# A change to a kernel

A Trainium2 kernel in Tile. Each change is traced through the code before it is run; then its result is given, and at the end why.

## The inputs

The reference program's inputs, by name, type and shape:

~~~text
L0_attn_x: float32 [8, 1024, 256]
L0_attn_Wq: float32 [16, 256, 64]
L0_attn_Wk: float32 [16, 256, 64]
L0_attn_Wv: float32 [16, 256, 64]
L0_attn_Wp: float32 [1024, 256]
L0_attn_bp: float32 [256]
L0_attn_rel_table: float32 [33, 16]
L0_ffn_W_r: float32 [256, 256]
L0_ffn_W_k: float32 [256, 256]
L0_ffn_W_v: float32 [256, 256]
L0_ffn_mu_r: float32 [256]
L0_ffn_mu_k: float32 [256]
~~~

## The kernel

This version passes the check below.

~~~python
from contextlib import ExitStack
import concourse.bass as bass
import concourse.tile as tile
from concourse import mybir
from concourse.masks import make_identity
from concourse._compat import with_exitstack
F32 = mybir.dt.float32
AF = mybir.ActivationFunctionType
ALU = mybir.AluOpType
AX = mybir.AxisListType
PSUM = bass.MemoryType.PSUM
EPS = 1e-5
MAX_REL = 16
MASKED = -1e30
ORDER = (7, 1, 6, 0, 5, 3, 4, 2)
@with_exitstack
def tile_attn_ffn_block(
    ctx: ExitStack,
    tc: tile.TileContext,
    x: bass.AP,
    Wq: bass.AP,
    Wk: bass.AP,
    Wv: bass.AP,
    Wp: bass.AP,
    bp: bass.AP,
    rel_table: bass.AP,
    W_r: bass.AP,
    W_k: bass.AP,
    W_v: bass.AP,
    mu_r: bass.AP,
    mu_k: bass.AP,
    out: bass.AP,
):
    nc = tc.nc
    B, T, C = x.shape
    H, _, D = Wq.shape
    P = 128
    NT = T // P
    NC = C // P
    NPAIR = H // 2
    NCP = NT // 2
    CT = 2 * P
    HB = 512
    BW = P + MAX_REL
    WL = P - 1 + BW
    QD = 32
    NQ = P // QD
    QSCALE = D**-0.5
    assert (NT, NC) == (8, 2)
    const = ctx.enter_context(tc.tile_pool(name="const", bufs=1))
    ctx.enter_context(tc.manual_schedule())
    ident = const.tile([P, P], F32, name="ident")
    make_identity(nc, ident)
    wp_sb = const.tile([P, NPAIR, C], F32, name="wp_sb")
    wrT = const.tile([P, NC, C], F32, name="wrT")
    wkT = const.tile([P, NC, C], F32, name="wkT")
    wvT = const.tile([P, NC, C], F32, name="wvT")
    bp_bc = const.tile([P, C], F32, name="bp_bc")
    mu = const.tile([P, 2, NC], F32, name="mu")
    onem = const.tile([P, 2, NC], F32, name="onem")
    bm = const.tile([P, H, BW], F32, name="bm")
    mhalf = const.tile([P, 2], F32, name="mhalf")
    nc.gpsimd.memset(mhalf, -0.5)
    dram = ctx.enter_context(tc.tile_pool(name="dram", bufs=1, space=bass.MemoryType.DRAM))
    ps_l = ctx.enter_context(tc.tile_pool(name="ps_l", bufs=1, space=PSUM))
    ps_h = ctx.enter_context(tc.tile_pool(name="ps_h", bufs=1, space=PSUM))
    ps_m = ctx.enter_context(tc.tile_pool(name="ps_m", bufs=2, space=PSUM))
    small = ctx.enter_context(tc.tile_pool(name="small", bufs=4))
    ins = ctx.enter_context(tc.tile_pool(name="ins", bufs=2))
    acts = ctx.enter_context(tc.tile_pool(name="acts", bufs=2))
    def pm_tile(name):
        return ps_m.tile([P, HB], F32, tag="pm", name=name)
    def load_rows(b, c, what):
        t = ins.tile(
            [P, 2, C], F32, tag=what, name=f"{what}_{b}_{c}", bufs=2 if what == "xin" else 1
        )
        nc.sync.dma_start(
            t, x[b, c * CT : (c + 1) * CT, :].rearrange("(n p) c -> p n c", p=P)
        )
        return t
    def load_weights(pr):
        res = []
        for name, w in (("wq", Wq), ("wk", Wk)):
            t = ins.tile([P, NC, P], F32, tag=name, name=f"{name}_{pr}")
            for cc in range(NC):
                nc.sync.dma_start(
                    t[:, cc, :].rearrange("p (h d) -> p h d", d=D),
                    w[2 * pr : 2 * pr + 2, cc * P : (cc + 1) * P, :].rearrange("h p d -> p h d"),
                )
            res.append(t)
        t = ins.tile([P, 2, NC, D], F32, tag="wv", name=f"wv_{pr}")
        nc.sync.dma_start(
            t.rearrange("p h c d -> p (h c) d"),
            Wv[2 * pr : 2 * pr + 2].rearrange("h (c p) d -> p (h c) d", p=P),
        )
        res.append(t)
        return res
    def norm_stats(src, what):
        st = small.tile([P, 2, 6], F32, tag="st", name=f"st_{what}")
        mv = small.tile([P, 2, 2], F32, tag="mv", name=f"mv_{what}")
        for i in range(2):
            nc.vector.bn_stats(st[:, i, :], src[:, i, :])
            nc.vector.bn_aggr(mv[:, i, :], st[:, i, :])
        ve = small.tile([P, 2], F32, tag="ve", name=f"ve_{what}")
        nc.vector.tensor_scalar(ve, mv[:, :, 1], EPS, None, ALU.add)
        rs = small.tile([P, 2], F32, tag="rs", name=f"rs_{what}")
        nc.gpsimd.tensor_tensor(rs, ve, mhalf, ALU.pow)
        nb = small.tile([P, 2], F32, tag="nb", name=f"nb_{what}")
        nc.vector.scalar_tensor_tensor(nb, mv[:, :, 0], -1.0, rs, ALU.mult, ALU.mult)
        return rs, nb
    def normed(dst, src, rn):
        rs, nb = rn
        for i in range(2):
            nc.gpsimd.tensor_scalar(
                dst[:, i, :], src[:, i, :], rs[:, i : i + 1], nb[:, i : i + 1], ALU.mult, ALU.add
            )
    def turned(dst, src, what):
        pm = pm_tile(f"pm_t_{what}")
        pmv = pm.rearrange("p (c t) -> p c t", c=NC)
        for k in range(2):
            for cc in range(NC):
                nc.tensor.transpose(
                    pmv[:, cc, k * P : (k + 1) * P], src[:, k, cc * P : (cc + 1) * P], ident
                )
        nc.scalar.copy(dst, pmv)
    first_rows = [load_rows(0, c, "xin") for c in range(2)]
    first_w = load_weights(0)
    with tc.tile_pool(name="prep", bufs=1) as prep:
        tab = prep.tile([P, MAX_REL + 1, H], F32, name="tab")
        nc.scalar.dma_start(
            tab.rearrange("p k h -> p (k h)"),
            rel_table[0 : MAX_REL + 1, :].rearrange("k h -> (k h)").partition_broadcast(P),
        )
        raws = []
        for src in (W_r, W_k, W_v):
            raw = prep.tile([P, NC, C], F32, tag="raw", name="raw", bufs=3)
            nc.scalar.dma_start(raw, src.rearrange("(k p) c -> p k c", p=P))
            raws.append(raw)
        nc.scalar.dma_start(bp_bc, bp.partition_broadcast(P))
        for i, m in enumerate((mu_r, mu_k)):
            nc.scalar.dma_start(mu[:, i, :], m.rearrange("(k p) -> p k", p=P))
        line = prep.tile([P, H, WL], F32, name="line")
        nc.gpsimd.memset(line[:, :, 0:P], 0.0)
        nc.gpsimd.memset(line[:, :, P + MAX_REL : WL], MASKED)
        nc.vector.tensor_tensor(
            line[:, :, P : P + MAX_REL],
            tab[:, 1 : MAX_REL + 1, :].rearrange("p k h -> p h k"),
            tab[:, 0:1, :].rearrange("p k h -> p h k").to_broadcast([P, H, MAX_REL]),
            ALU.subtract,
        )
        skew = dram.tile([P, H * WL], F32, name="skew")
        nc.sync.dma_start(skew, line.rearrange("p h w -> p (h w)"))
        moved = bass.AP(
            tensor=skew.tensor,
            offset=skew.offset + P - 1,
            ap=[[H * WL - 1, P], [WL, H], [1, BW]],
        )
        nc.sync.dma_start(bm, moved)
        nc.vector.tensor_scalar(onem, mu, -1.0, 1.0, ALU.mult, ALU.add)
        for raw, dst, scale in zip(raws, (wrT, wkT, wvT), (1.0, 1.0, 0.5)):
            pm = pm_tile("pm_w")
            pmv = pm.rearrange("p (c t) -> p c t", c=NC)
            for cc in range(NC):
                for dd in range(NC):
                    nc.tensor.transpose(
                        pmv[:, cc, dd * P : (dd + 1) * P], raw[:, dd, cc * P : (cc + 1) * P], ident
                    )
            nc.scalar.mul(dst, pmv, scale)
    nc.sync.dma_start(wp_sb, Wp.rearrange("(k p) c -> p k c", p=P))
    turnp = ctx.enter_context(tc.tile_pool(name="turnp", bufs=1))
    turn_l = turnp.tile([P, NT, NQ, 2, 2, QD], F32, name="turn_l")
    nc.vector.memset(turn_l[:, NT - 1, :, 0, :, :], 0.0)
    def stages_in(b, halves):
        for c in range(NCP):
            box = {}
            def s0(c=c, box=box):
                box["x"] = first_rows[c] if b == 0 and c < 2 else load_rows(b, c, "xin")
            def s1(c=c, box=box):
                box["rn"] = norm_stats(box["x"], f"in_{b}_{c}")
            def s2(c=c, box=box):
                xn = acts.tile([P, 2, C], F32, tag="xn", name=f"xn_in_{b}_{c}")
                normed(xn, box["x"], box["rn"])
                box["xn"] = xn
            def s3(c=c, box=box):
                if c % 2 == 0:
                    halves.append(
                        acts.tile([P, NC, HB], F32, tag=f"xnT{c // 2}", name=f"xnT_{b}_{c // 2}")
                    )
                o = (c % 2) * CT
                turned(halves[c // 2][:, :, o : o + CT], box["xn"], f"in_{b}_{c}")
            yield from (s0, s1, s2, s3)
    def stages_out(b, c, oT, ys):
        box = {}
        def s0():
            box["x"] = load_rows(b, c, "xre")
            box["ao"] = acts.tile([P, 2, C], F32, tag="ao", name=f"ao_{b}_{c}")
        def mm(k):
            def go():
                pm = pm_tile(f"pm_p_{b}_{c}_{k}")
                for pr in range(NPAIR):
                    nc.tensor.matmul(
                        pm[:, :C],
                        oT[pr, c][:, k * P : (k + 1) * P],
                        wp_sb[:, pr, :],
                        start=(pr == 0),
                        stop=(pr == NPAIR - 1),
                    )
                nc.vector.tensor_tensor(box["ao"][:, k, :], pm[:, :C], bp_bc, ALU.add)
            return go
        def s3():
            box["rn"] = norm_stats(box["ao"], f"ao_{b}_{c}")
        def s4():
            y = acts.tile([P, 2, C], F32, tag=f"y{c}", name=f"y_{b}_{c}", bufs=1)
            normed(y, box["ao"], box["rn"])
            nc.gpsimd.tensor_tensor(y, y, box["x"], ALU.add)
            ys[c] = y
        return [s0, mm(0), mm(1), s3, s4]
    def stages_ffn(b, c, ys, carry):
        box = {}
        def s0():
            box["rn"] = norm_stats(ys[c], f"y_{b}_{c}")
        def s1():
            box["yn"] = acts.tile([P, 2, C], F32, tag="xn", name=f"yn_{b}_{c}")
            normed(box["yn"], ys[c], box["rn"])
        def s2():
            ynT = acts.tile([P, NC, CT + 1], F32, tag="ynT", name=f"ynT_{b}_{c}", bufs=1)
            if c == 0:
                nc.gpsimd.memset(ynT[:, :, 0], 0.0)
            else:
                nc.gpsimd.tensor_copy(ynT[:, :, 0], carry[0])
            turned(ynT[:, :, 1 : CT + 1], box["yn"], f"y_{b}_{c}")
            if c + 1 < NCP:
                carry[:] = [small.tile([P, NC], F32, tag="carry", name=f"carry_{b}_{c}")]
                nc.gpsimd.tensor_copy(carry[0], ynT[:, :, CT])
            box["ynT"] = ynT
        def mix(w, name):
            def go():
                ynT = box["ynT"]
                t = acts.tile([P, NC, CT], F32, tag=name, name=f"{name}_{b}_{c}", bufs=1)
                for cc in range(NC):
                    nc.scalar.mul(t[:, cc, :], ynT[:, cc, 0:CT], onem[:, w, cc : cc + 1])
                    nc.vector.scalar_tensor_tensor(
                        t[:, cc, :],
                        ynT[:, cc, 1 : CT + 1],
                        mu[:, w, cc : cc + 1],
                        t[:, cc, :],
                        ALU.mult,
                        ALU.add,
                    )
                box[name] = t
            return go
        def keys():
            pm = pm_tile(f"pm_k_{b}_{c}")
            pmv = pm.rearrange("p (k f) -> p k f", k=2)
            for dd in range(NC):
                for cc in range(NC):
                    nc.tensor.matmul(
                        pmv[:, dd, :],
                        wkT[:, cc, dd * P : (dd + 1) * P],
                        box["xk"][:, cc, :],
                        start=(cc == 0),
                        stop=(cc == NC - 1),
                    )
            ka = acts.tile([P, NC, CT], F32, tag="ka", name=f"ka_{b}_{c}", bufs=1)
            nc.scalar.activation(ka, pmv, AF.Relu)
            nc.gpsimd.tensor_tensor(ka, ka, ka, ALU.mult)
            box["ka"] = ka
        def second(lhs, w, what):
            pm = pm_tile(f"pm_{what}_{b}_{c}")
            pmv = pm.rearrange("p (k f) -> p k f", k=2)
            for kk in range(2):
                for cc in range(NC):
                    nc.tensor.matmul(
                        pmv[:, kk, :],
                        lhs[:, cc, kk * P : (kk + 1) * P],
                        w[:, cc, :],
                        start=(cc == 0),
                        stop=(cc == NC - 1),
                    )
            return pmv
        def gate():
            r = acts.tile([P, 2, C], F32, tag="r", name=f"r_{b}_{c}", bufs=1)
            nc.scalar.activation(r, second(box["xr"], wrT, "r"), AF.Tanh, scale=0.5)
            box["r"] = r
        def values():
            f = acts.tile([P, 2, C], F32, tag="ao", name=f"f_{b}_{c}")
            nc.vector.scalar_tensor_tensor(
                f, box["r"], 1.0, second(box["ka"], wvT, "v"), ALU.add, ALU.mult
            )
            box["f"] = f
        def s8():
            box["rn2"] = norm_stats(box["f"], f"f_{b}_{c}")
        def s9():
            f = box["f"]
            normed(f, f, box["rn2"])
            nc.gpsimd.tensor_tensor(f, f, ys[c], ALU.add)
            nc.sync.dma_start(
                out[b, c * CT : (c + 1) * CT, :].rearrange("(n p) c -> p n c", p=P), f
            )
        return [s0, s1, s2, mix(1, "xk"), mix(0, "xr"), keys, gate, values, s8, s9]
    def project(b, pr, name, w, g, half, dst, scale):
        pm = pm_tile(f"pm_{name}_{b}_{pr}_{g}")
        for cc in range(NC):
            nc.tensor.matmul(
                pm, w[:, cc, :], half[:, cc, :], start=(cc == 0), stop=(cc == NC - 1)
            )
        nc.scalar.mul(dst[:, g * HB : (g + 1) * HB], pm, scale)
    def project_v(b, pr, w, g, half, v):
        pm = pm_tile(f"pm_v_{b}_{pr}_{g}")
        pmv = pm.rearrange("p (k f) -> p k f", f=P)
        for k in range(NT // 2):
            for cc in range(NC):
                nc.tensor.matmul(
                    pmv[:, k, :],
                    half[:, cc, k * P : (k + 1) * P],
                    w[:, :, cc, :],
                    start=(cc == 0),
                    stop=(cc == NC - 1),
                )
        nc.scalar.copy(v[:, g * NT // 2 : (g + 1) * NT // 2, :], pmv)
    def scores(st, tb):
        n = (tb + 1) * P
        pool, size, tag = (ps_l, T, "sl") if n > HB else (ps_h, HB, "sh")
        s = pool.tile([P, 2, size], F32, tag=tag, name=f"s_{st['what']}_{tb}")
        for c0 in range(0, n, HB):
            c1 = min(n, c0 + HB)
            for hh in range(2):
                rows = slice(hh * D, (hh + 1) * D)
                nc.tensor.matmul(
                    s[:, hh, c0:c1],
                    st["q"][rows, tb * P : (tb + 1) * P],
                    st["k"][rows, c0:c1],
                    start=True,
                    stop=True,
                )
        return s
    def attend(st, k, o):
        pm = pm_tile(f"pm_o_{st['what']}_{k}")
        d = st["d"][k]
        long = 2 * k + 2 > NT // 2
        for jt in range(2 * k + 2):
            for hh in range(2):
                rows = slice(hh * D, (hh + 1) * D)
                if not long:
                    t0 = 0 if jt <= 2 * k else 1
                    dst = pm[rows, t0 * P : CT].rearrange("p (t j) -> p t j", j=P)
                    src = d[:, jt, t0:2, hh, :]
                elif jt <= 2 * k:
                    dst = pm[rows, :CT].rearrange("p (g j) -> p g j", j=QD)
                    src = d[:, jt, :, :, hh, :].rearrange("p q t j -> p (q t) j")
                else:
                    dst = pm[rows, :CT].rearrange("p (q t j) -> p q t j", t=2, j=QD)[:, :, 1, :]
                    src = d[:, jt, :, 1, hh, :]
                nc.tensor.matmul(
                    dst,
                    st["v"][:, jt, rows],
                    src,
                    start=(jt == 0),
                    stop=(jt == 2 * k + 1),
                )
        if long:
            nc.scalar.copy(
                o.rearrange("p (t q j) -> p t q j", t=2, j=QD),
                pm[:, :CT].rearrange("p (q t j) -> p t q j", t=2, j=QD),
            )
        else:
            nc.scalar.copy(o, pm[:, :CT])
    units = [(b, pr) for b in range(B) for pr in range(NPAIR)]
    NU = len(units)
    xnT = {b: [] for b in range(B)}
    oT = {b: {} for b in range(B)}
    ys = {b: {} for b in range(B)}
    state = {}
    weights = {0: first_w}
    def unit(u):
        if u not in state:
            b, pr = units[u]
            state[u] = {
                "what": f"{b}_{pr}",
                "q": acts.tile([P, T], F32, tag="q", name=f"q_{b}_{pr}"),
                "k": acts.tile([P, T], F32, tag="k", name=f"k_{b}_{pr}"),
                "v": acts.tile([P, NT, P], F32, tag="v", name=f"v_{b}_{pr}"),
                "d": {},
            }
        return state[u]
    def do_qk(u, name, g):
        if u < NU:
            b, pr = units[u]
            i, scale = {"q": (0, QSCALE), "k": (1, 1.0)}[name]
            project(b, pr, name, weights[u][i], g, xnT[b][g], unit(u)[name], scale)
    def do_v(u, g):
        b, pr = units[u]
        project_v(b, pr, weights[u][2], g, xnT[b][g], unit(u)["v"])
    def do_av(u, k):
        if u >= 0:
            b, pr = units[u]
            o = acts.tile([P, CT], F32, tag=f"oT{k}", name=f"oT_{b}_{pr}_{k}", bufs=NPAIR + 1)
            attend(state[u], k, o)
            oT[b][pr, k] = o
    def soft_a(u, tb, s):
        n = (tb + 1) * P
        w = min(n, BW)
        pr = units[u][1]
        nc.vector.tensor_tensor(
            s[:, :, n - w : n], s[:, :, n - w : n], bm[:, 2 * pr : 2 * pr + 2, BW - w :], ALU.add
        )
        nmax = small.tile([P, 2], F32, tag="nmax", name=f"nmax_{u}_{tb}")
        nc.vector.tensor_reduce(nmax, s[:, :, :n], AX.X, ALU.max, negate=True)
        tot = small.tile([P, 2], F32, tag="tot", name=f"tot_{u}_{tb}")
        return {"u": u, "tb": tb, "s": s, "nmax": nmax, "tot": tot, "p": []}
    def soft_exp(z, hh):
        n = (z["tb"] + 1) * P
        size, tag = (T, "pl") if n > HB else (HB, "ph")
        p = acts.tile([P, size], F32, tag=tag, name=f"p_{z['u']}_{z['tb']}_{hh}", bufs=3)
        nc.scalar.activation(
            p[:, :n],
            z["s"][:, hh, :n],
            AF.Exp,
            bias=z["nmax"][:, hh : hh + 1],
            scale=1.0,
            accum_out=z["tot"][:, hh : hh + 1],
        )
        z["p"].append(p)
    def soft_scale(z):
        n = (z["tb"] + 1) * P
        rcp = small.tile([P, 2], F32, tag="rcp", name=f"rcp_{z['u']}_{z['tb']}")
        nc.vector.reciprocal(rcp, z["tot"])
        for hh in range(2):
            p = z["p"][hh]
            nc.gpsimd.tensor_scalar(
                p[:, :n], p[:, :n], rcp[:, hh : hh + 1], 1.0, ALU.mult, ALU.mult
            )
    def turn_long(z, hh):
        tb = z["tb"]
        n = (tb + 1) * P
        nc.vector.transpose(
            turn_l[:, : tb + 1, :, tb % 2, hh, :].rearrange("p a r j -> p (a r) j"),
            z["p"][hh][:, :n].rearrange("p (a j) -> p a j", j=QD),
        )
    def shuffle(u, k):
        nj = 2 * k + 2
        d = turnp.tile([P, NT, NQ, 2, 2, QD], F32, tag="dl", name=f"d_{u}_{k}")
        for r in range(NQ):
            for q in range(NQ):
                nc.sync.dma_start(
                    d[r * QD : (r + 1) * QD, :nj, q, :, :, :].rearrange("p a t h j -> p a (t h j)"),
                    turn_l[q * QD : (q + 1) * QD, :nj, r, :, :, :].rearrange(
                        "p a t h j -> p a (t h j)"
                    ),
                )
        state[u]["d"][k] = d
    def turn_short(z):
        tb, u = z["tb"], z["u"]
        k, m = tb // 2, tb + 1
        if tb % 2:
            state[u]["d"][k] = turnp.tile(
                [P, NT // 2, 2, 2, P], F32, tag="dh", name=f"d_{u}_{k}"
            )
        d = state[u]["d"][k]
        both = 2 * m * P <= HB
        for hh in range(2):
            if hh == 0 or not both:
                pm = pm_tile(f"pm_x_{u}_{tb}_{hh}")
                pmv = pm.rearrange("p (a j) -> p a j", j=P)
            o = hh * m if both else 0
            for j in range(m):
                nc.tensor.transpose(pmv[:, o + j, :], z["p"][hh][:, j * P : (j + 1) * P], ident)
            if not both:
                nc.scalar.copy(d[:, :m, tb % 2, hh, :], pmv[:, :m, :])
        if both:
            nc.scalar.copy(
                d[:, :m, tb % 2, :, :], pmv[:, : 2 * m, :].rearrange("p (h a) j -> p a h j", h=2)
            )
    steps = [(u, tb) for u in range(NU) for tb in ORDER]
    def run_all(stages):
        for s in stages:
            s()
    run_all(stages_in(0, xnT[0]))
    for name in "kq":
        for g in range(2):
            do_qk(0, name, g)
    out_q, ffn_q, in_q, carry = [], [], [], []
    started = [False] * B
    live = {}
    live[0] = scores(unit(0), ORDER[0])
    soft = {}
    for i in range(len(steps) + 2):
        u, it = divmod(i, NT)
        b = min(u, NU - 1) // NPAIR
        pr = u % NPAIR
        if i + 1 < len(steps):
            nu, ntb = steps[i + 1]
            live[i + 1] = scores(unit(nu), ntb)
        fill = []
        if it == 0 and u < NU:
            fill = [lambda: do_v(u, 0)]
            if u + 1 < NU:
                weights[u + 1] = load_weights(units[u + 1][1])
            if pr == 0 and b + 1 < B:
                in_q = list(stages_in(b + 1, xnT[b + 1]))
        elif it == 1 and u < NU:
            fill = [lambda: do_v(u, 1)]
        elif it == 2:
            fill = [lambda: do_av(u - 1, 2)]
        elif it == 3:
            fill = [lambda: do_av(u - 1, 1)]
        elif it == 4:
            fill = [lambda: do_qk(u + 1, "k", 0), lambda: do_qk(u + 1, "q", 1)]
        elif it == 5:
            fill = [lambda: do_qk(u + 1, "k", 1)]
        elif it == 6:
            fill = [lambda: do_av(u, 3), lambda: do_qk(u + 1, "q", 0)]
        elif it == 7:
            fill = [lambda: do_av(u, 0)]
        if fill:
            fill[0]()
        if i < len(steps):
            soft[i] = soft_a(*steps[i], live.pop(i))
            soft_exp(soft[i], 0)
        for f in fill[1:]:
            f()
        if i < len(steps):
            soft_exp(soft[i], 1)
        if 0 <= i - 1 < len(steps):
            soft_scale(soft[i - 1])
        if i - 2 >= 0:
            z = soft.pop(i - 2)
            if z["tb"] >= NT // 2:
                for hh in range(2):
                    turn_long(z, hh)
                if z["tb"] % 2 == 0:
                    shuffle(z["u"], z["tb"] // 2)
            else:
                turn_short(z)
        done = None
        if it in (6, 7) and pr == NPAIR - 1 and u < NU:
            done = (b, 3 if it == 6 else 0)
        elif it in (2, 3) and pr == 0 and u > 0 and u < NU:
            done = (b - 1, 2 if it == 2 else 1)
        if ffn_q and it != 6:
            ffn_q.pop(0)()
        if out_q:
            out_q.pop(0)()
            if 0 in ys[turn_of] and not ffn_q and not started[turn_of]:
                started[turn_of] = True
                for c in range(NCP):
                    ffn_q += stages_ffn(turn_of, c, ys[turn_of], carry)
        if done:
            turn_of = done[0]
            out_q += stages_out(*done, oT[done[0]], ys[done[0]])
        if in_q and it % 2 == 1:
            in_q.pop(0)()
        if u < NU and it == 3 and pr == NPAIR - 1:
            run_all(in_q)
            in_q = []
    run_all(out_q)
    b = B - 1
    for k in (2, 1):
        do_av(NU - 1, k)
    for k in (2, 1):
        run_all(stages_out(b, k, oT[b], ys[b]))
    for c in [] if started[b] else range(NCP):
        run_all(stages_ffn(b, c, ys[b], carry))
    run_all(ffn_q)
_INS = [
    "L0_attn_x",
    "L0_attn_Wq",
    "L0_attn_Wk",
    "L0_attn_Wv",
    "L0_attn_Wp",
    "L0_attn_bp",
    "L0_attn_rel_table",
    "L0_ffn_W_r",
    "L0_ffn_W_k",
    "L0_ffn_W_v",
    "L0_ffn_mu_r",
    "L0_ffn_mu_k",
]
_OUTS = [((8, 1024, 256), "float32")]
def kernel(**inputs):
    import numpy as _np
    import concourse.bacc as _bacc
    import concourse.tile as _tile
    from concourse import mybir as _mybir
    from concourse.bass_utils import run_bass_kernel_spmd as _run
    nc = _bacc.Bacc("TRN2", target_bir_lowering=False, num_devices=1)
    arrays, args = {}, []
    for name in _INS:
        a = _np.ascontiguousarray(inputs[name])
        arrays[f"in_{name}_dram"] = a
        args.append(nc.dram_tensor(f"in_{name}_dram", a.shape, _mybir.dt.from_np(a.dtype), kind="ExternalInput").ap())
    for i, (shape, dtype) in enumerate(_OUTS):
        dt = _mybir.dt.from_np(_np.dtype(dtype))
        args.append(nc.dram_tensor(f"out_{i}_dram", shape, dt, kind="ExternalOutput").ap())
    with _tile.TileContext(nc) as tc:
        tile_attn_ffn_block(tc, *args)
    r = _run(nc, [arrays], core_ids=[0])
    got = tuple(r.results[0][f"out_{i}_dram"] for i in range(len(_OUTS)))
    return got[0]
~~~

## The check

Each version is built for the chip and then run in the instruction-level simulator with its race detector on. The run must end, and the outputs must be finite and agree with the reference within bounds. A version can fail by a data race, a semaphore race, a deadlock, NaN or inf, wrong values, a read of memory that it has not written, or a refusal by the build. The simulator fills memory that was never written with NaN and refuses most reads of bytes that still belong to an earlier tile. Tile gives a tile its slot at its first write; tiles of one tag take their slots in the order in which the code first writes them, while other ready work may be reordered; a deadlock over slots is found when the kernel is built.

## Change 1, to the kernel above

~~~diff
--- before.py
+++ after.py
@@ -78,38 +78,42 @@
             t, x[b, c * CT : (c + 1) * CT, :].rearrange("(n p) c -> p n c", p=P)
         )
         return t
-    def load_weights(pr):
+    def load_wqk(pr):
         res = []
         for name, w in (("wq", Wq), ("wk", Wk)):
-            t = ins.tile([P, NC, P], F32, tag=name, name=f"{name}_{pr}")
+            t = ins.tile([P, NC, P], F32, tag=name, name=f"{name}_{pr}", bufs=1)
             for cc in range(NC):
                 nc.sync.dma_start(
                     t[:, cc, :].rearrange("p (h d) -> p h d", d=D),
                     w[2 * pr : 2 * pr + 2, cc * P : (cc + 1) * P, :].rearrange("h p d -> p h d"),
                 )
             res.append(t)
-        t = ins.tile([P, 2, NC, D], F32, tag="wv", name=f"wv_{pr}")
+        return res
+    def load_wv(pr):
+        t = ins.tile([P, 2, NC, D], F32, tag="wv", name=f"wv_{pr}", bufs=1)
         nc.sync.dma_start(
             t.rearrange("p h c d -> p (h c) d"),
             Wv[2 * pr : 2 * pr + 2].rearrange("h (c p) d -> p (h c) d", p=P),
         )
-        res.append(t)
-        return res
+        return [t]
     def norm_stats(src, what):
         st = small.tile([P, 2, 6], F32, tag="st", name=f"st_{what}")
         mv = small.tile([P, 2, 2], F32, tag="mv", name=f"mv_{what}")
         for i in range(2):
             nc.vector.bn_stats(st[:, i, :], src[:, i, :])
+        for i in range(2):
             nc.vector.bn_aggr(mv[:, i, :], st[:, i, :])
         ve = small.tile([P, 2], F32, tag="ve", name=f"ve_{what}")
         nc.vector.tensor_scalar(ve, mv[:, :, 1], EPS, None, ALU.add)
+        nm = small.tile([P, 2], F32, tag="nm", name=f"nm_{what}")
+        nc.vector.tensor_scalar(nm, mv[:, :, 0], -1.0, None, ALU.mult)
+        return ve, nm
+    def normed(dst, src, rn, what):
+        ve, nm = rn
         rs = small.tile([P, 2], F32, tag="rs", name=f"rs_{what}")
         nc.gpsimd.tensor_tensor(rs, ve, mhalf, ALU.pow)
         nb = small.tile([P, 2], F32, tag="nb", name=f"nb_{what}")
-        nc.vector.scalar_tensor_tensor(nb, mv[:, :, 0], -1.0, rs, ALU.mult, ALU.mult)
-        return rs, nb
-    def normed(dst, src, rn):
-        rs, nb = rn
+        nc.gpsimd.tensor_tensor(nb, nm, rs, ALU.mult)
         for i in range(2):
             nc.gpsimd.tensor_scalar(
                 dst[:, i, :], src[:, i, :], rs[:, i : i + 1], nb[:, i : i + 1], ALU.mult, ALU.add
@@ -123,105 +127,60 @@
                     pmv[:, cc, k * P : (k + 1) * P], src[:, k, cc * P : (cc + 1) * P], ident
                 )
         nc.scalar.copy(dst, pmv)
-    first_rows = [load_rows(0, c, "xin") for c in range(2)]
-    first_w = load_weights(0)
-    with tc.tile_pool(name="prep", bufs=1) as prep:
-        tab = prep.tile([P, MAX_REL + 1, H], F32, name="tab")
-        nc.scalar.dma_start(
-            tab.rearrange("p k h -> p (k h)"),
-            rel_table[0 : MAX_REL + 1, :].rearrange("k h -> (k h)").partition_broadcast(P),
-        )
-        raws = []
-        for src in (W_r, W_k, W_v):
-            raw = prep.tile([P, NC, C], F32, tag="raw", name="raw", bufs=3)
-            nc.scalar.dma_start(raw, src.rearrange("(k p) c -> p k c", p=P))
-            raws.append(raw)
-        nc.scalar.dma_start(bp_bc, bp.partition_broadcast(P))
-        for i, m in enumerate((mu_r, mu_k)):
-            nc.scalar.dma_start(mu[:, i, :], m.rearrange("(k p) -> p k", p=P))
-        line = prep.tile([P, H, WL], F32, name="line")
-        nc.gpsimd.memset(line[:, :, 0:P], 0.0)
-        nc.gpsimd.memset(line[:, :, P + MAX_REL : WL], MASKED)
-        nc.vector.tensor_tensor(
-            line[:, :, P : P + MAX_REL],
-            tab[:, 1 : MAX_REL + 1, :].rearrange("p k h -> p h k"),
-            tab[:, 0:1, :].rearrange("p k h -> p h k").to_broadcast([P, H, MAX_REL]),
-            ALU.subtract,
-        )
-        skew = dram.tile([P, H * WL], F32, name="skew")
-        nc.sync.dma_start(skew, line.rearrange("p h w -> p (h w)"))
-        moved = bass.AP(
-            tensor=skew.tensor,
-            offset=skew.offset + P - 1,
-            ap=[[H * WL - 1, P], [WL, H], [1, BW]],
-        )
-        nc.sync.dma_start(bm, moved)
-        nc.vector.tensor_scalar(onem, mu, -1.0, 1.0, ALU.mult, ALU.add)
-        for raw, dst, scale in zip(raws, (wrT, wkT, wvT), (1.0, 1.0, 0.5)):
-            pm = pm_tile("pm_w")
-            pmv = pm.rearrange("p (c t) -> p c t", c=NC)
-            for cc in range(NC):
-                for dd in range(NC):
-                    nc.tensor.transpose(
-                        pmv[:, cc, dd * P : (dd + 1) * P], raw[:, dd, cc * P : (cc + 1) * P], ident
-                    )
-            nc.scalar.mul(dst, pmv, scale)
-    nc.sync.dma_start(wp_sb, Wp.rearrange("(k p) c -> p k c", p=P))
-    turnp = ctx.enter_context(tc.tile_pool(name="turnp", bufs=1))
-    turn_l = turnp.tile([P, NT, NQ, 2, 2, QD], F32, name="turn_l")
-    nc.vector.memset(turn_l[:, NT - 1, :, 0, :, :], 0.0)
-    def stages_in(b, halves):
-        for c in range(NCP):
-            box = {}
-            def s0(c=c, box=box):
-                box["x"] = first_rows[c] if b == 0 and c < 2 else load_rows(b, c, "xin")
-            def s1(c=c, box=box):
-                box["rn"] = norm_stats(box["x"], f"in_{b}_{c}")
-            def s2(c=c, box=box):
-                xn = acts.tile([P, 2, C], F32, tag="xn", name=f"xn_in_{b}_{c}")
-                normed(xn, box["x"], box["rn"])
-                box["xn"] = xn
-            def s3(c=c, box=box):
-                if c % 2 == 0:
-                    halves.append(
-                        acts.tile([P, NC, HB], F32, tag=f"xnT{c // 2}", name=f"xnT_{b}_{c // 2}")
-                    )
-                o = (c % 2) * CT
-                turned(halves[c // 2][:, :, o : o + CT], box["xn"], f"in_{b}_{c}")
-            yield from (s0, s1, s2, s3)
+    def stages_in(b, c, halves):
+        box = {}
+        def s0():
+            box["x"] = load_rows(b, c, "xin")
+        def s1():
+            box["rn"] = norm_stats(box["x"], f"in_{b}_{c}")
+        def s2():
+            box["xn"] = acts.tile([P, 2, C], F32, tag="xn", name=f"xn_in_{b}_{c}")
+            normed(box["xn"], box["x"], box["rn"], f"in_{b}_{c}")
+        def s3():
+            if c % 2 == 0:
+                halves.append(
+                    acts.tile([P, NC, HB], F32, tag=f"xnT{c // 2}", name=f"xnT_{b}_{c // 2}")
+                )
+            o = (c % 2) * CT
+            turned(halves[c // 2][:, :, o : o + CT], box["xn"], f"in_{b}_{c}")
+        return [s0, s1, s2, s3]
     def stages_out(b, c, oT, ys):
         box = {}
+        def mm(k):
+            box["pm"] = pm_tile(f"pm_p_{b}_{c}_{k}")
+            for pr in range(NPAIR):
+                nc.tensor.matmul(
+                    box["pm"][:, :C],
+                    oT[pr, c][:, k * P : (k + 1) * P],
+                    wp_sb[:, pr, :],
+                    start=(pr == 0),
+                    stop=(pr == NPAIR - 1),
+                )
+        def bias(k):
+            nc.vector.tensor_tensor(box["ao"][:, k, :], box["pm"][:, :C], bp_bc, ALU.add)
         def s0():
             box["x"] = load_rows(b, c, "xre")
             box["ao"] = acts.tile([P, 2, C], F32, tag="ao", name=f"ao_{b}_{c}")
-        def mm(k):
-            def go():
-                pm = pm_tile(f"pm_p_{b}_{c}_{k}")
-                for pr in range(NPAIR):
-                    nc.tensor.matmul(
-                        pm[:, :C],
-                        oT[pr, c][:, k * P : (k + 1) * P],
-                        wp_sb[:, pr, :],
-                        start=(pr == 0),
-                        stop=(pr == NPAIR - 1),
-                    )
-                nc.vector.tensor_tensor(box["ao"][:, k, :], pm[:, :C], bp_bc, ALU.add)
-            return go
+            mm(0)
+        def s1():
+            bias(0)
+            mm(1)
+        def s2():
+            bias(1)
+            box["rn"] = norm_stats(box["ao"], f"ao_{b}_{c}")
         def s3():
-            box["rn"] = norm_stats(box["ao"], f"ao_{b}_{c}")
-        def s4():
             y = acts.tile([P, 2, C], F32, tag=f"y{c}", name=f"y_{b}_{c}", bufs=1)
-            normed(y, box["ao"], box["rn"])
+            normed(y, box["ao"], box["rn"], f"ao_{b}_{c}")
             nc.gpsimd.tensor_tensor(y, y, box["x"], ALU.add)
             ys[c] = y
-        return [s0, mm(0), mm(1), s3, s4]
+        return [s0, s1, s2, s3]
     def stages_ffn(b, c, ys, carry):
         box = {}
         def s0():
             box["rn"] = norm_stats(ys[c], f"y_{b}_{c}")
         def s1():
             box["yn"] = acts.tile([P, 2, C], F32, tag="xn", name=f"yn_{b}_{c}")
-            normed(box["yn"], ys[c], box["rn"])
+            normed(box["yn"], ys[c], box["rn"], f"y_{b}_{c}")
         def s2():
             ynT = acts.tile([P, NC, CT + 1], F32, tag="ynT", name=f"ynT_{b}_{c}", bufs=1)
             if c == 0:
@@ -229,27 +188,29 @@
             else:
                 nc.gpsimd.tensor_copy(ynT[:, :, 0], carry[0])
             turned(ynT[:, :, 1 : CT + 1], box["yn"], f"y_{b}_{c}")
+            box["ynT"] = ynT
+        def s3():
+            ynT = box["ynT"]
             if c + 1 < NCP:
                 carry[:] = [small.tile([P, NC], F32, tag="carry", name=f"carry_{b}_{c}")]
                 nc.gpsimd.tensor_copy(carry[0], ynT[:, :, CT])
-            box["ynT"] = ynT
-        def mix(w, name):
-            def go():
-                ynT = box["ynT"]
+            for w, name in ((1, "xk"), (0, "xr")):
                 t = acts.tile([P, NC, CT], F32, tag=name, name=f"{name}_{b}_{c}", bufs=1)
                 for cc in range(NC):
                     nc.scalar.mul(t[:, cc, :], ynT[:, cc, 0:CT], onem[:, w, cc : cc + 1])
+                box[name] = t
+        def s4():
+            for w, name in ((1, "xk"), (0, "xr")):
+                for cc in range(NC):
                     nc.vector.scalar_tensor_tensor(
-                        t[:, cc, :],
-                        ynT[:, cc, 1 : CT + 1],
+                        box[name][:, cc, :],
+                        box["ynT"][:, cc, 1 : CT + 1],
                         mu[:, w, cc : cc + 1],
-                        t[:, cc, :],
+                        box[name][:, cc, :],
                         ALU.mult,
                         ALU.add,
                     )
-                box[name] = t
-            return go
-        def keys():
+        def s5():
             pm = pm_tile(f"pm_k_{b}_{c}")
             pmv = pm.rearrange("p (k f) -> p k f", k=2)
             for dd in range(NC):
@@ -261,10 +222,8 @@
                         start=(cc == 0),
                         stop=(cc == NC - 1),
                     )
-            ka = acts.tile([P, NC, CT], F32, tag="ka", name=f"ka_{b}_{c}", bufs=1)
-            nc.scalar.activation(ka, pmv, AF.Relu)
-            nc.gpsimd.tensor_tensor(ka, ka, ka, ALU.mult)
-            box["ka"] = ka
+            box["ka"] = acts.tile([P, NC, CT], F32, tag="ka", name=f"ka_{b}_{c}", bufs=1)
+            nc.scalar.activation(box["ka"], pmv, AF.Relu)
         def second(lhs, w, what):
             pm = pm_tile(f"pm_{what}_{b}_{c}")
             pmv = pm.rearrange("p (k f) -> p k f", k=2)
@@ -278,26 +237,26 @@
                         stop=(cc == NC - 1),
                     )
             return pmv
-        def gate():
-            r = acts.tile([P, 2, C], F32, tag="r", name=f"r_{b}_{c}", bufs=1)
-            nc.scalar.activation(r, second(box["xr"], wrT, "r"), AF.Tanh, scale=0.5)
-            box["r"] = r
-        def values():
+        def s6():
+            nc.gpsimd.tensor_tensor(box["ka"], box["ka"], box["ka"], ALU.mult)
+            box["r"] = acts.tile([P, 2, C], F32, tag="r", name=f"r_{b}_{c}", bufs=1)
+            nc.scalar.activation(box["r"], second(box["xr"], wrT, "r"), AF.Tanh, scale=0.5)
+        def s7():
+            box["pv"] = second(box["ka"], wvT, "v")
+        def s8():
             f = acts.tile([P, 2, C], F32, tag="ao", name=f"f_{b}_{c}")
-            nc.vector.scalar_tensor_tensor(
-                f, box["r"], 1.0, second(box["ka"], wvT, "v"), ALU.add, ALU.mult
-            )
+            nc.vector.scalar_tensor_tensor(f, box["r"], 1.0, box["pv"], ALU.add, ALU.mult)
             box["f"] = f
-        def s8():
-            box["rn2"] = norm_stats(box["f"], f"f_{b}_{c}")
+            box["rn2"] = norm_stats(f, f"f_{b}_{c}")
         def s9():
             f = box["f"]
-            normed(f, f, box["rn2"])
+            normed(f, f, box["rn2"], f"f_{b}_{c}")
             nc.gpsimd.tensor_tensor(f, f, ys[c], ALU.add)
+        def s10():
             nc.sync.dma_start(
-                out[b, c * CT : (c + 1) * CT, :].rearrange("(n p) c -> p n c", p=P), f
+                out[b, c * CT : (c + 1) * CT, :].rearrange("(n p) c -> p n c", p=P), box["f"]
             )
-        return [s0, s1, s2, mix(1, "xk"), mix(0, "xr"), keys, gate, values, s8, s9]
+        return [s0, s1, s2, s3, s4, s5, s6, s7, s8, s9, s10]
     def project(b, pr, name, w, g, half, dst, scale):
         pm = pm_tile(f"pm_{name}_{b}_{pr}_{g}")
         for cc in range(NC):
@@ -371,7 +330,7 @@
     oT = {b: {} for b in range(B)}
     ys = {b: {} for b in range(B)}
     state = {}
-    weights = {0: first_w}
+    weights = {}
     def unit(u):
         if u not in state:
             b, pr = units[u]
@@ -394,10 +353,11 @@
     def do_av(u, k):
         if u >= 0:
             b, pr = units[u]
-            o = acts.tile([P, CT], F32, tag=f"oT{k}", name=f"oT_{b}_{pr}_{k}", bufs=NPAIR + 1)
+            o = acts.tile([P, CT], F32, tag=f"oT{k}", name=f"oT_{b}_{pr}_{k}", bufs=NPAIR)
             attend(state[u], k, o)
             oT[b][pr, k] = o
-    def soft_a(u, tb, s):
+    def soft_max(i, s):
+        u, tb = steps[i]
         n = (tb + 1) * P
         w = min(n, BW)
         pr = units[u][1]
@@ -407,29 +367,27 @@
         nmax = small.tile([P, 2], F32, tag="nmax", name=f"nmax_{u}_{tb}")
         nc.vector.tensor_reduce(nmax, s[:, :, :n], AX.X, ALU.max, negate=True)
         tot = small.tile([P, 2], F32, tag="tot", name=f"tot_{u}_{tb}")
-        return {"u": u, "tb": tb, "s": s, "nmax": nmax, "tot": tot, "p": []}
-    def soft_exp(z, hh):
-        n = (z["tb"] + 1) * P
-        size, tag = (T, "pl") if n > HB else (HB, "ph")
-        p = acts.tile([P, size], F32, tag=tag, name=f"p_{z['u']}_{z['tb']}_{hh}", bufs=3)
-        nc.scalar.activation(
-            p[:, :n],
-            z["s"][:, hh, :n],
-            AF.Exp,
-            bias=z["nmax"][:, hh : hh + 1],
-            scale=1.0,
-            accum_out=z["tot"][:, hh : hh + 1],
-        )
-        z["p"].append(p)
+        return {"u": u, "tb": tb, "n": n, "s": s, "nmax": nmax, "tot": tot, "p": []}
+    def soft_exp(z):
+        size, tag, bufs = (T, "pl", 4) if z["n"] > HB else (HB, "ph", 3)
+        for hh in range(2):
+            p = acts.tile([P, size], F32, tag=tag, name=f"p_{z['u']}_{z['tb']}_{hh}", bufs=bufs)
+            nc.scalar.activation(
+                p[:, : z["n"]],
+                z["s"][:, hh, : z["n"]],
+                AF.Exp,
+                bias=z["nmax"][:, hh : hh + 1],
+                scale=1.0,
+                accum_out=z["tot"][:, hh : hh + 1],
+            )
+            z["p"].append(p)
+    def soft_rcp(z):
+        z["rcp"] = small.tile([P, 2], F32, tag="rcp", name=f"rcp_{z['u']}_{z['tb']}")
+        nc.vector.reciprocal(z["rcp"], z["tot"])
     def soft_scale(z):
-        n = (z["tb"] + 1) * P
-        rcp = small.tile([P, 2], F32, tag="rcp", name=f"rcp_{z['u']}_{z['tb']}")
-        nc.vector.reciprocal(rcp, z["tot"])
         for hh in range(2):
-            p = z["p"][hh]
-            nc.gpsimd.tensor_scalar(
-                p[:, :n], p[:, :n], rcp[:, hh : hh + 1], 1.0, ALU.mult, ALU.mult
-            )
+            p = z["p"][hh][:, : z["n"]]
+            nc.gpsimd.tensor_scalar(p, p, z["rcp"][:, hh : hh + 1], 1.0, ALU.mult, ALU.mult)
     def turn_long(z, hh):
         tb = z["tb"]
         n = (tb + 1) * P
@@ -439,7 +397,7 @@
         )
     def shuffle(u, k):
         nj = 2 * k + 2
-        d = turnp.tile([P, NT, NQ, 2, 2, QD], F32, tag="dl", name=f"d_{u}_{k}")
+        d = turnp.tile([P, nj, NQ, 2, 2, QD], F32, tag=f"d{k}", name=f"d_{u}_{k}")
         for r in range(NQ):
             for q in range(NQ):
                 nc.sync.dma_start(
@@ -472,72 +430,125 @@
                 d[:, :m, tb % 2, :, :], pmv[:, : 2 * m, :].rearrange("p (h a) j -> p a h j", h=2)
             )
     steps = [(u, tb) for u in range(NU) for tb in ORDER]
-    def run_all(stages):
-        for s in stages:
-            s()
-    run_all(stages_in(0, xnT[0]))
-    for name in "kq":
-        for g in range(2):
-            do_qk(0, name, g)
+    def run(*lists, lag=0):
+        n = max(len(s) + i * lag for i, s in enumerate(lists))
+        for t in range(n):
+            for i, s in enumerate(lists):
+                if 0 <= t - i * lag < len(s):
+                    s[t - i * lag]()
+    live = {}
+    with tc.tile_pool(name="prep", bufs=1) as prep:
+        tab = prep.tile([P, MAX_REL + 1, H], F32, name="tab")
+        nc.scalar.dma_start(
+            tab.rearrange("p k h -> p (k h)"),
+            rel_table[0 : MAX_REL + 1, :].rearrange("k h -> (k h)").partition_broadcast(P),
+        )
+        first = [stages_in(0, c, xnT[0]) for c in range(NCP)]
+        for c in range(2):
+            first[c].pop(0)()
+        weights[0] = load_wqk(0) + load_wv(0)
+        raws = []
+        for src in (W_r, W_k, W_v):
+            raw = prep.tile([P, NC, C], F32, tag="raw", name="raw", bufs=3)
+            nc.scalar.dma_start(raw, src.rearrange("(k p) c -> p k c", p=P))
+            raws.append(raw)
+        nc.scalar.dma_start(bp_bc, bp.partition_broadcast(P))
+        for i, m in enumerate((mu_r, mu_k)):
+            nc.scalar.dma_start(mu[:, i, :], m.rearrange("(k p) -> p k", p=P))
+        line = prep.tile([P, H, WL], F32, name="line")
+        nc.gpsimd.memset(line[:, :, 0:P], 0.0)
+        nc.gpsimd.memset(line[:, :, P + MAX_REL : WL], MASKED)
+        run(first[0], first[1], lag=1)
+        nc.vector.tensor_tensor(
+            line[:, :, P : P + MAX_REL],
+            tab[:, 1 : MAX_REL + 1, :].rearrange("p k h -> p h k"),
+            tab[:, 0:1, :].rearrange("p k h -> p h k").to_broadcast([P, H, MAX_REL]),
+            ALU.subtract,
+        )
+        for c in range(2, NCP):
+            first[c].pop(0)()
+        skew = dram.tile([P, H * WL], F32, name="skew")
+        nc.sync.dma_start(skew, line.rearrange("p h w -> p (h w)"))
+        moved = bass.AP(
+            tensor=skew.tensor,
+            offset=skew.offset + P - 1,
+            ap=[[H * WL - 1, P], [WL, H], [1, BW]],
+        )
+        nc.sync.dma_start(bm, moved)
+        do_qk(0, "k", 0)
+        do_qk(0, "q", 0)
+        run(first[2], first[3], lag=1)
+        do_qk(0, "k", 1)
+        do_qk(0, "q", 1)
+        weights[1] = load_wqk(1)
+        live[0] = scores(unit(0), ORDER[0])
+        nc.vector.tensor_scalar(onem, mu, -1.0, 1.0, ALU.mult, ALU.add)
+        for raw, dst, scale in zip(raws, (wrT, wkT, wvT), (1.0, 1.0, 0.5)):
+            pm = pm_tile("pm_w")
+            pmv = pm.rearrange("p (c t) -> p c t", c=NC)
+            for cc in range(NC):
+                for dd in range(NC):
+                    nc.tensor.transpose(
+                        pmv[:, cc, dd * P : (dd + 1) * P], raw[:, dd, cc * P : (cc + 1) * P], ident
+                    )
+            nc.scalar.mul(dst, pmv, scale)
+    nc.sync.dma_start(wp_sb, Wp.rearrange("(k p) c -> p k c", p=P))
+    turnp = ctx.enter_context(tc.tile_pool(name="turnp", bufs=1))
+    turn_l = turnp.tile([P, NT, NQ, 2, 2, QD], F32, name="turn_l")
+    nc.vector.memset(turn_l[:, NT - 1, :, 0, :, :], 0.0)
+    soft = {0: soft_max(0, live.pop(0))}
     out_q, ffn_q, in_q, carry = [], [], [], []
     started = [False] * B
-    live = {}
-    live[0] = scores(unit(0), ORDER[0])
-    soft = {}
+    turn_of = -1
     for i in range(len(steps) + 2):
         u, it = divmod(i, NT)
-        b = min(u, NU - 1) // NPAIR
-        pr = u % NPAIR
+        b, pr = divmod(u, NPAIR)
         if i + 1 < len(steps):
             nu, ntb = steps[i + 1]
             live[i + 1] = scores(unit(nu), ntb)
-        fill = []
+        if it == 2 and u + 1 < NU:
+            weights[u + 1] += load_wv(units[u + 1][1])
+        if it == 7 and u + 2 < NU:
+            weights[u + 2] = load_wqk(units[u + 2][1])
+        if it == 0 and pr == 0 and b + 1 < B:
+            in_q = sum((stages_in(b + 1, c, xnT[b + 1]) for c in range(NCP)), [])
+        if i < len(steps):
+            soft_exp(soft[i])
+        if i < len(steps) and i % 2:
+            soft_rcp(soft[i])
+        if i + 1 < len(steps):
+            soft[i + 1] = soft_max(i + 1, live.pop(i + 1))
+        if i < len(steps) and i % 2 == 0:
+            soft_rcp(soft[i])
+        if i < len(steps):
+            soft_scale(soft[i])
+        old = soft.pop(i - 2) if i >= 2 else None
+        if old and i % 2 == 0:
+            for hh in range(2):
+                turn_long(old, hh)
+            if old["tb"] % 2 == 0:
+                shuffle(old["u"], old["tb"] // 2)
         if it == 0 and u < NU:
-            fill = [lambda: do_v(u, 0)]
-            if u + 1 < NU:
-                weights[u + 1] = load_weights(units[u + 1][1])
-            if pr == 0 and b + 1 < B:
-                in_q = list(stages_in(b + 1, xnT[b + 1]))
+            do_v(u, 0)
+            do_qk(u + 1, "k", 0)
         elif it == 1 and u < NU:
-            fill = [lambda: do_v(u, 1)]
+            do_v(u, 1)
         elif it == 2:
-            fill = [lambda: do_av(u - 1, 2)]
+            do_av(u - 1, 3)
         elif it == 3:
-            fill = [lambda: do_av(u - 1, 1)]
+            do_av(u - 1, 1)
         elif it == 4:
-            fill = [lambda: do_qk(u + 1, "k", 0), lambda: do_qk(u + 1, "q", 1)]
+            do_qk(u + 1, "k", 1)
         elif it == 5:
-            fill = [lambda: do_qk(u + 1, "k", 1)]
+            do_qk(u + 1, "q", 1)
         elif it == 6:
-            fill = [lambda: do_av(u, 3), lambda: do_qk(u + 1, "q", 0)]
+            do_qk(u + 1, "q", 0)
+            do_av(u - 1, 2)
         elif it == 7:
-            fill = [lambda: do_av(u, 0)]
-        if fill:
-            fill[0]()
-        if i < len(steps):
-            soft[i] = soft_a(*steps[i], live.pop(i))
-            soft_exp(soft[i], 0)
-        for f in fill[1:]:
-            f()
-        if i < len(steps):
-            soft_exp(soft[i], 1)
-        if 0 <= i - 1 < len(steps):
-            soft_scale(soft[i - 1])
-        if i - 2 >= 0:
-            z = soft.pop(i - 2)
-            if z["tb"] >= NT // 2:
-                for hh in range(2):
-                    turn_long(z, hh)
-                if z["tb"] % 2 == 0:
-                    shuffle(z["u"], z["tb"] // 2)
-            else:
-                turn_short(z)
-        done = None
-        if it in (6, 7) and pr == NPAIR - 1 and u < NU:
-            done = (b, 3 if it == 6 else 0)
-        elif it in (2, 3) and pr == 0 and u > 0 and u < NU:
-            done = (b - 1, 2 if it == 2 else 1)
-        if ffn_q and it != 6:
+            do_av(u, 0)
+        if old and i % 2:
+            turn_short(old)
+        if ffn_q:
             ffn_q.pop(0)()
         if out_q:
             out_q.pop(0)()
@@ -545,23 +556,21 @@
                 started[turn_of] = True
                 for c in range(NCP):
                     ffn_q += stages_ffn(turn_of, c, ys[turn_of], carry)
+        done = None
+        if it == 7 and pr == NPAIR - 1:
+            done = (b, 0)
+        elif it in (2, 3, 6) and pr == 0 and 0 < u < NU:
+            done = (b - 1, {2: 3, 3: 1, 6: 2}[it])
         if done:
             turn_of = done[0]
             out_q += stages_out(*done, oT[done[0]], ys[done[0]])
         if in_q and it % 2 == 1:
             in_q.pop(0)()
-        if u < NU and it == 3 and pr == NPAIR - 1:
-            run_all(in_q)
-            in_q = []
-    run_all(out_q)
     b = B - 1
-    for k in (2, 1):
+    for k in (3, 1, 2):
         do_av(NU - 1, k)
-    for k in (2, 1):
-        run_all(stages_out(b, k, oT[b], ys[b]))
-    for c in [] if started[b] else range(NCP):
-        run_all(stages_ffn(b, c, ys[b], carry))
-    run_all(ffn_q)
+    run(out_q, *(stages_out(b, k, oT[b], ys[b]) for k in (3, 1, 2)), lag=3)
+    run(*(stages_ffn(b, c, ys[b], carry) for c in range(NCP)), lag=3)
 _INS = [
     "L0_attn_x",
     "L0_attn_Wq",
~~~

### Trace

1. The diff, in order.
- `load_weights` splits into `load_wqk` and `load_wv`; tags wq, wk, wv go to bufs=1.
- `norm_stats` returns `ve, nm`; `normed` computes `rs` and `nb` on GpSimd. Tag nm is new.
- Setup moves down into the prep pool and is interleaved with `stages_in`.
- `stages_out` has 4 stages and keeps `box["pm"]` across them.
- `stages_ffn` has 11 stages and keeps `box["pv"]` across one boundary.
- Tag oT{k} goes from NPAIR+1 to NPAIR; pl has 4 buffers, ph keeps 3; tag dl becomes d2 and d3.
- The loop runs `soft_max` one step ahead, moves the fills after the exps, and drops `run_all(in_q)`. The tail uses `run(..., lag=3)`.

2. What is NPAIR? `"p (h d)"` over P=128 with h=2 gives D=64. In the old loop, ffn_q holds 40 stages and drains 7 per 8 trips. Relative to a batch's start, `started` can only be set in trips 8..18. Stages starting at trip 9 end at 53. With period 8*NPAIR=32 the next window closes at 50, so a batch would be lost. A version that passes therefore needs more than 4 pairs; H=16, NPAIR=8 is taken for the space sum as the tighter case beside 6.

3. Does SBUF still hold everything at H=16, with tiles padded to 32 bytes?
- const: 512+8192+6144+1024+96+9216 = 25184.
- small: (64+32+8*32)*4 = 1408.
- ins: 4096+2048+3072 = 9216.
- acts: q,k,v 24576; xn 4096; xnT 16384; ao 4096; y 8192; ynT 2080; xk,xr 4096; ka,r 4096; pl 16384; ph 6144; oT 32768; total 122912.
- turnp: 16384+16384+12288+8192 = 53248.

The sum is 211968. The Trainium skill's SBUF page gives about 208 KiB usable, about 212,800 bytes, so about 850 remain. Prep needs 17344+6144+1088 = 24576, less than turnp after it.

4. Weights with one buffer. `load_wqk(1)` follows the four `do_qk(0,...)`. In unit u, `do_qk(u+1,...)` runs at it 0, 4, 5, 6, and `load_wqk(u+2)` at it 7. `do_v(u,...)` reads wv at it 0 and 1; `load_wv` for u+1 comes at it 2 and is appended at index 2. The last unit is guarded by `u + 1 < NU`. Closed.

5. Is xnT complete without `run_all(in_q)`? There are 16 stages, popped 4 per unit. `do_qk(u+1,"k",0)` at it 0 of the last pair needs 8; 4*(NPAIR-1) is at least 20 for six pairs. `"k",1` at it 4 needs 16 and has at least 22. Both halves are written.

6. Norms. `ve` and `nm` are written by VectorE before `normed`; `mhalf` by memset at the start. All new GpSimd operands are in SBUF. Input, output and ffn streams hold at most three pairs of four slots. xn holds one input tile and one ffn tile, which is its two slots.

7. Output and ffn queues. Block 0 is queued at it 7 and popped at relative trips 0..3; ys[0] appears at 3 and ffn starts at 4. Block 3 takes 4..7, block 1 takes 8..11, block 2 takes 12..15. Ffn c=1 starts at 15, after ys[1] at 11; c=2 starts at 26, after ys[2] at 15. Ffn ends at 47. The next batch's start is at 48+3 or later, so the queue is empty. y3 is rewritten at 48+7 or later, after 46.

8. oT with NPAIR slots. oT0 is read at trips 0 and 1 and rewritten at 7. oT3 is read at 4 and 5, rewritten at 10. oT1 is read at 8 and 9, rewritten at 11. oT2 is read at 12 and 13, rewritten at 14. All reads come first.

9. Attention buffers. d3 is filled at it 4, read by `do_av(u-1,3)` at it 2 of the next unit, refilled at it 4. d2 is filled at it 0 of the next unit, read at it 6. dh: k=1 is read at it 3 before `turn_short` of tb=1 takes the slot; k=0 is read at it 7 before tb=3 takes it. turn_l element NT-1, t=0 is memset, and later leftovers are finite and not consumed. v of u-1 is read until it 6 of u, and two slots suffice.

10. Scores. Long and short steps alternate, so `scores(i+1)` reuses the slot whose last reader is `soft_exp(i-1)`, a trip earlier. `soft_max(0)` comes after the DMA into bm. At it 7, `scores` of the next unit finds q and k filled at 0, 4, 5, 6. PSUM is 4+2+2 = 8 banks.

11. Can pm be exhausted by tiles held across trips? Out tiles are held over 0→2, 4→6, 8→10, 12→14. pv is held over 11→12, 22→23, and so on. At trip 12 the ffn pop frees pv before the out pop writes. At most one is held.

12. Can ph and pm form a cycle? At an odd trip, `soft_exp(i)` second half needs a fourth ph tile, while `p(i-2)` is freed by the transposes of `turn_short(old)`, written later. With u=NPAIR, it=1, block 0 holds one pm; `do_v(u,1)` takes the other; the transposes need its `nc.scalar.copy`, written after the waiting exp on ScalarE. In strict written order on each engine that closes a cycle: exp waits on transposes, transposes on copy, copy behind exp. The `bias(0)` that frees the other pm also stands behind `soft_rcp(i)`, which reads `tot`.

13. Step 12 holds only if ScalarE may not take the copy first. The check says only first writes within a tag keep code order, and other ready work may be reordered. The copy reads pm and writes v, both free of the exp. It can go ahead, free pm, let the transposes run and free ph. `manual_schedule()` may forbid this, but its meaning is not printed. Tag order alone gives no cycle.

14. Tail. `out_q` holds two stages; lag 3 makes block lists overlap by one trip, earlier list first. In ffn, xr is read by s6 before the next list's s3 writes it; carry is written at 3c+3 and read at 3c+5; ka, r, ynT and f are released before their next writes.

15. Weighing: data, space and indices close. The riskiest place is the fourth ph tile with a pm held, closed by the independent `nc.scalar.copy` being free to run first. The forecast is a pass, with a slot deadlock at build as the main rival should `manual_schedule()` fix each engine's order.

Verdict before the run: it passes the check (chance of passing: 57 in 100).

### Result

The version deadlocked.

~~~text
DeadlockException: Deadlock detected!
Tile p_8_1_1_2808 (needed by I-2809, InstActivation from kernel.py::375) is waiting for a slot of tag 'ph' of pool 'acts' (bufs=3); all of that tag's slots are held by p_7_2_0_2706, p_7_2_1_2708, p_8_1_0_2806.
Tile pm_x_7_2_0_2828 (needed by I-2829, InstMatmult from kernel.py::425) is waiting for a slot of tag 'pm' of pool 'ps_m' (bufs=2); all of that tag's slots are held by pm_p_0_0_0_2792, pm_v_1_0_1_2818.
If the tiles on a line above must be live at the same time, raise bufs= for their tag or give some of them another tag.
  line 604, in kernel: with _tile.TileContext(nc) as tc:
~~~

## Trying a fix

Step 12 found this cycle: p_8_1_1_2808 lacks a fourth ph slot, pm_x_7_2_0_2828 waits behind pm_p_0_0_0_2792 and pm_v_1_0_1_2818. Step 13's escape failed. A fourth ph buffer breaks it for every odd trip; ka takes xk's slot to pay for it.

~~~diff
--- before.py
+++ after.py
@@ -223,5 +223,5 @@
                         stop=(cc == NC - 1),
                     )
-            box["ka"] = acts.tile([P, NC, CT], F32, tag="ka", name=f"ka_{b}_{c}", bufs=1)
+            box["ka"] = acts.tile([P, NC, CT], F32, tag="xk", name=f"ka_{b}_{c}", bufs=1)
             nc.scalar.activation(box["ka"], pmv, AF.Relu)
         def second(lhs, w, what):
@@ -370,5 +370,5 @@
         return {"u": u, "tb": tb, "n": n, "s": s, "nmax": nmax, "tot": tot, "p": []}
     def soft_exp(z):
-        size, tag, bufs = (T, "pl", 4) if z["n"] > HB else (HB, "ph", 3)
+        size, tag, bufs = (T, "pl", 4) if z["n"] > HB else (HB, "ph", 4)
         for hh in range(2):
             p = acts.tile([P, size], F32, tag=tag, name=f"p_{z['u']}_{z['tb']}_{hh}", bufs=bufs)
@@ -571,5 +571,5 @@
         do_av(NU - 1, k)
     run(out_q, *(stages_out(b, k, oT[b], ys[b]) for k in (3, 1, 2)), lag=3)
-    run(*(stages_ffn(b, c, ys[b], carry) for c in range(NCP)), lag=3)
+    run(*(stages_ffn(b, c, ys[b], carry) for c in range(NCP)), lag=4)
 _INS = [
     "L0_attn_x",
~~~

Two short steps now hold four ph tiles, so an exp waits only for transposes written a trip earlier. The extra 2048 bytes exceed the about 850 left, but dropping tag ka returns 2048. The Relu already follows the last matmul on xk, and lag 4 puts s7 before the next block's s3 in the tail. The remaining risk is another slot cycle over pm that this one hid, or a value error; neither shows in a recount. Chance of passing: 82 in 100.

The patched version passed the check.

The run confirms that the fourth ph buffer removes the reported deadlock; the patched version was not run on a chip. It cures the fault and keeps the loop's order. It gives up separate slots for xk and ka, and one trip of overlap between ffn blocks in the tail. The slot sharing and `lag=4` were not tested alone. "written a trip earlier" is wrong: `turn_short` ran two trips earlier.

## Why change 1 failed

Each engine keeps its written order here, and a slot is released only when its last reader has run. The code enters `tc.manual_schedule()`, and the deadlock fits this reading, since the copy out of the do_v tile had no other visible obstacle.

Before the change, `fill[0]()` stood ahead of the exps, the first of which had a free third ph slot. `mm(k)` read its pm tile out within the same stage. So when the second exp waited, no copy or bias addition that had to free pm for the transposes it waited for stood behind it.

On a chip. The build stops while the instructions are being ordered, so no program exists and nothing reaches a chip.

The trace in hindsight. Step 12 found the exact cycle, and step 13 dismissed it: "The copy reads pm and writes v, both free of the exp. It can go ahead". That took the general sentence that ready work may be reordered and applied it under `ctx.enter_context(tc.manual_schedule())`, although the step itself noted that this call might forbid it. Data independence does not move an instruction ahead in an engine's written order. Step 15 carried the same escape into the forecast.

The printed code supported the stricter reading. The change hand-places every `soft_rcp`, `soft_max` and fill, which is most useful if written order is kept. Comparing buffer counts would also have helped. The change raised pl to 4 slots but left ph at 3, although both kinds of step run their two exps before the older pair is turned, as they did before the change.

Step 11's "At most one is held" is right. With `do_v` added, however, that one fills the two-slot tag. Step 3's byte total recounts correctly. It leaves too little for a fourth ph buffer, which is why the patched version also had to share a slot.

To carry over. When a change under `tc.manual_schedule()` moves an instruction that may wait for a slot ahead of work that frees a slot, of its own tag or another, or holds a PSUM tile across loop trips, follow every slot release through each engine's written order. Do not count on a data-independent copy to overtake a waiting instruction on its own engine there.
